# A change to a kernel

A Trainium2 kernel in Tile. Each change is traced through the code before it is run; then its result is given, and at the end why.

## The inputs

From the reference program:

~~~python
kernel_name = 'mk_xattn_seq_d2_seqx_r4_242e9b'
~~~

The reference program's inputs, by name, type and shape:

~~~text
x: float32 [2, 1024, 256]
ctx_1024: float32 [2, 64, 256]
mask_BxS2_ik0: int32 [2, 64]
L0_xattn_sa_ln_g: float32 [256]
L0_xattn_sa_ln_b: float32 [256]
L0_xattn_sa_in_w: float32 [768, 256]
L0_xattn_sa_in_b: float32 [768]
L0_xattn_sa_out_w: float32 [256, 256]
L0_xattn_sa_out_b: float32 [256]
L0_xattn_ca_q_ln_g: float32 [256]
L0_xattn_ca_q_ln_b: float32 [256]
L0_xattn_ca_kv_ln_g: float32 [256]
L0_xattn_ca_kv_ln_b: float32 [256]
L0_xattn_ca_in_w: float32 [768, 256]
L0_xattn_ca_in_b: float32 [768]
L0_xattn_ca_out_w: float32 [256, 256]
L0_xattn_ca_out_b: float32 [256]
L0_xattn_moe_ln_g: float32 [256]
L0_xattn_moe_ln_b: float32 [256]
L0_xattn_router_w: float32 [8, 256]
L0_xattn_router_b: float32 [8]
L0_xattn_e_fc1_w: float32 [8, 1024, 256]
L0_xattn_e_fc1_b: float32 [8, 1024]
L0_xattn_e_fc2_w: float32 [8, 256, 1024]
L0_xattn_e_fc2_b: float32 [8, 256]
L1_xattn_ln0_w: float32 [256]
L1_xattn_ln0_b: float32 [256]
L1_xattn_qkv_w: float32 [768, 256]
L1_xattn_sa_proj_w: float32 [256, 256]
L1_xattn_ln1_w: float32 [256]
L1_xattn_ln1_b: float32 [256]
L1_xattn_q_w: float32 [256, 256]
L1_xattn_k_w: float32 [256, 256]
L1_xattn_v_w: float32 [256, 256]
L1_xattn_ca_proj_w: float32 [256, 256]
L1_xattn_ln2_w: float32 [256]
L1_xattn_ln2_b: float32 [256]
L1_xattn_fc1_w: float32 [1024, 256]
L1_xattn_fc1_b: float32 [1024]
L1_xattn_fc2_w: float32 [256, 1024]
L1_xattn_fc2_b: float32 [256]
~~~

## The kernel

This version passes the check below. Parts that the changes do not touch are left out, as marked.

~~~python
import math
from contextlib import ExitStack
import concourse.bass as bass
import concourse.tile as tile
from concourse import mybir
from concourse.masks import make_identity
from concourse._compat import with_exitstack
F32 = mybir.dt.float32
F32R = mybir.dt.float32r
I32 = mybir.dt.int32
U32 = mybir.dt.uint32
AF = mybir.ActivationFunctionType
ALU = mybir.AluOpType
AX = mybir.AxisListType
PSUM = bass.MemoryType.PSUM
ENG = mybir.EngineType
P = 128
B, S, D, H, DH = 2, 1024, 256, 16, 16
SK = 64
E, DFF = 8, 1024
NT = B * S // P
TB = S // P
SCALE = 0.25
EPS = 1e-5
GUESS = 0x5F3759DF
LEAD = 10
CELL = 3.3
RATE = (1.05, 1.0)
VW = 18
NK = 5
# ... lines 31 to 38 stand in the diff
WIDE = D + 4
LNS = ["sa", "cq", "ckv", "moe", "ln0", "ln1", "ln2"]
C_LN = {n: 4 * i for i, n in enumerate(LNS)}
C_Q = [28 + 8 * i for i in range(4)]
C_K = [32 + 8 * i for i in range(4)]
C_LOW = 136
C_IOTA = 60
C_BASE = 68
C_TOK = 76
C_FILL = 92
C_SLOT = 100
C_TILE = 123
C_RB = 131
# ... lines 52 to 58 stand in the diff
W_O, W_V, W_Q, W_K = 0, 512, 1024, 1536
NSELF = 2048
X_Q, NCROSS = 512, 1024
X_K, X_V, NCTX = 0, 512, 1024
W_B1, W_1, W_2, W_B2 = 0, 8, 2056, 4104
NFF = 4360
class Task:
    def __init__(self, steps, cost, first=-99, last=None, mark=None, after=(), rank=0, light=False):
        self.steps, self.left, self.first, self.light = steps, cost, first, light
        self.soft, self.last = last is None, 9999 if last is None else last
        self.mark, self.after, self.rank = mark, after, rank
class Stream:
    def __init__(self, rate):
        self.tasks, self.made, self.rate = [], set(), rate
    def add(self, steps, cost, **k):
        self.tasks.append(Task(steps, cost, **k))
    def advance(self, t, cell=0):
        cost, wait = next(t.steps, None), None
# ... lines 77 to 80 left out
        if cost is None:
            self.tasks.remove(t)
            self.made.add(t.mark)
        elif cost <= 0.0:
            t.first = max(t.first, cell + max(1, math.ceil(-cost / CELL)))
        else:
            t.left -= cost
            if wait is not None:
                t.first = max(t.first, cell + max(1, math.ceil(wait / CELL)))
            if done:
                self.tasks.remove(t)
                self.made.add(t.mark)
        return cost
    def steady(self, cell, most):
        spent = 0.0
        for t in sorted((t for t in self.tasks if t.light), key=lambda t: -t.rank):
            if spent < most and t.first <= cell and self.made.issuperset(t.after):
# ... lines 98 to 111 left out
        most, cost = self.rate, 0.0
# ... lines 113 to 122 left out
        assert mark in self.made, mark
    def rest(self, later, cell, mark=None):
        now, ready = 0.0, {t: (t.first - cell) * CELL for t in self.tasks}
        while (self.tasks or later) and (mark is None or mark not in self.made):
# ... lines 127 to 158 left out
):
    nc = tc.nc
    const = ctx.enter_context(tc.tile_pool(name="const", bufs=1))
    wpool = ctx.enter_context(tc.tile_pool(name="wpool", bufs=1))
    small = ctx.enter_context(tc.tile_pool(name="small", bufs=2))
# ... lines 164 to 168 left out
    free = list(range(8))
# ... lines 170 to 175 left out
    cols = const.tile([P, NCOL], F32, name="cols")
    def load_x(t, n):
        nc.sync.dma_start(out=x_sb[:, t : t + n, :], in_=x_view[:, t : t + n, :])
    weights = {}
    def load_attention(i):
        of, n, tag = (cross_w, NCROSS, "wc") if i % 2 else (self_w, NSELF, "ws")
        weights[i] = wpool.tile([P, n], F32, tag=tag, name=f"w_att{i}")
# ... lines 183 to 206 left out
    ones = const.tile([P, P], F32, name="ones")
# ... lines 208 to 240 left out
        for _ in range(3):
# ... lines 242 to 257 left out
    def center(src, pair, held, tag, pool=small):
# ... lines 259 to 267 left out
    def turned(xns):
        i, tp = bank()
        tp = tp.rearrange("p (k n) -> p k n", k=2)
# ... lines 271 to 274 left out
    def affine(dst, i, tp, ln):
        c = C_LN[ln]
        for k in range(2):
            nc.scalar.activation(
                dst[:, k, :], tp[:, k, :], AF.Identity,
                bias=cols[:, c + 2 + k : c + 3 + k], scale=cols[:, c + k : c + k + 1],
            )
        free.append(i)
    def norm_task(first, nt, ln, dst, tag, pool=small, held=None, engine=None):
# ... lines 284 to 289 left out
        for t0 in range(0, nt, 2):
# ... lines 291 to 293 left out
            i, tp = turned(xns)
            affine(dst[:, :, t0 * P : (t0 + 2) * P], i, tp, ln)
            yield 1.0, 1.8
    def norm_pairs(first, nt, ln, dst, tag, arrive):
# ... lines 298 to 310 left out
        for n in range(nt // 2):
# ... lines 312 to 315 left out
            i, tp = turned(center(src, (2 * n, 2 * n + 1), (mv, rs), tag))
# ... lines 317 to 387 left out
    def self_attention(layer, tail, heads, arrive, extra, when_ready, beside=None):
# ... lines 389 to 392 left out
        def results_pool():
            side = {"side": "right"} if layer else {}
            return tail.enter_context(tc.tile_pool(name=f"opool{layer}", bufs=2, **side))
        def weights_pool():
            return pools.enter_context(tc.tile_pool(name=f"qpool{layer}", bufs=1, side="right"))
        if layer == 0:
            opool = results_pool()
        vpool = (tail if layer else pools).enter_context(
            tc.tile_pool(name=f"vpool{layer}", bufs=2)
# ... lines 402 to 407 left out
        stage, turn, beginning = [mixture.spare], [0, 1], ExitStack()
# ... lines 409 to 418 left out
        xT, V, ot, sums, acc = {}, {}, {}, {}, {}
# ... lines 420 to 424 left out
        def x_turned(b):
            xT[b] = vpool.tile([P, 2, S], F32, tag="xT", name=f"xT_{names}{b}", bufs=1)
            return xT[b]
        held = []
# ... lines 429 to 474 left out
        def project_heads(b, pair, blk, at, bias, to):
# ... lines 476 to 488 left out
            hi, lo = parts[:, 0], parts[:, 1]
# ... lines 490 to 503 left out
        def keys(b, pair):
            parts = k_parts[4 * layer + 2 * b + pair]
            for blk in range(2):
                to = parts[:, :, 512 * blk : 512 * (blk + 1)]
                yield from project_heads(b, pair, blk, W_K, C_K[att], to)
            yield -2.5
            for g in range(2):
                k = 4 * b + 2 * pair + g
                def load(k=k, g=g):
                    nc.sync.dma_start(
                        out=KS[k % NK].bitcast(F32),
                        in_=parts[:, 64 * g : 64 * (g + 1)].rearrange("l p s -> p l s"),
                    )
                when_free(8 * (k + 4 - NK) + 8 if k >= NK else -99, load)
        def queries(b, qh, pair):
# ... lines 519 to 522 left out
            for g in range(2):
                def load(g=g):
                    for part in range(2):
                        rows = parts[part, 64 * g : 64 * (g + 1)]
                        nc.sync.dma_start(
                            out=QS[2 * pair + g][part].bitcast(F32),
                            in_=rows.unsqueeze(1).to_broadcast([64, 2, 512]),
                        )
                when_free(8 * (h + g - 3) if h >= 4 else -99, load)
        def twice():
            t = staged(1).rearrange("p (n d) -> p n d", d=P)
            for g in range(2):
                for n, at in enumerate((W_Q, W_K)):
                    for k in range(2):
                        lo = at + k * D + 64 * g
# ... lines 538 to 542 left out
        def first_group(g, ws):
# ... lines 544 to 558 left out
            hi, whole = [staged(0)[:, 512 * n : 512 * (n + 1)] for n in range(2)]
            bias = cols[:, C_TWICE + 4 + 2 * layer + g : C_TWICE + 5 + 2 * layer + g]
# ... lines 561 to 574 left out
        def add_heads(b, qh, pair):
            h = 8 * b + 4 * qh + 2 * pair
            last = 8 * h - LEAD - 8
# ... lines 578 to 596 left out
        def finish(h, cell):
# ... lines 598 to 600 left out
            if layer == 0 and h >= 8 * B - 2:
                if g == 3:
                    stream.add(
                        side_by_side([acc.pop(h - 1), acc.pop(h)], ot[b, qh][:, 1, :]), 2.0,
                        mark="compact", rank=80,
# ... lines 606 to 614 left out
            if g % 2 == 1:
                by = opool.tile([P, 512], F32, tag="by", name=f"by_{names}{h}", bufs=1)
# ... lines 617 to 621 left out
                late = 3 + 2 * slow
# ... lines 623 to 659 left out
        def project(b, qh, after=()):
# ... lines 661 to 667 left out
        def score(kind, cell, j):
# ... lines 669 to 672 left out
            if kind == "a":
# ... lines 674 to 676 left out
                to = mx[h][:, qc, j, kh : kh + 1]
# ... lines 678 to 692 left out
        def scores(lanes):
# ... lines 694 to 696 left out
            while any(lanes):
                done = []
                for lane, now in zip(lanes, at):
# ... lines 700 to 707 left out
                    last = now[0] == len(products)
# ... lines 709 to 718 left out
                if wave == 3 or not any(lanes):
                    half = len(emptied) // 2
# ... lines 721 to 730 left out
        def collect(h):
            at = reduced[0] if reduced[0] in free else free[-1]
            top = banks[:, at, :16].rearrange("p (c j) -> p c j", c=4)
            hi, lo = [spread[h % 2][:, :, n::32] for n in range(2)]
            both = mx.pop(h)
# ... lines 736 to 770 left out
        def begin():
# ... lines 772 to 903 left out
    def context_task(layer, w, c, pool):
# ... lines 905 to 909 left out
        if layer == 0:
# ... lines 911 to 913 left out
            i, tp = turned(xns)
            affine(kv, i, tp, "ckv")
        else:
            i, tp = turned([src(t) for t in range(B)])
# ... lines 918 to 933 left out
        for u in range(2):
            for g in range(2):
                bias = C_K[att] + 2 * u + g
# ... lines 937 to 954 left out
        for u in range(2):
            half = slice(SK * u, SK * (u + 1))
# ... lines 957 to 963 left out
    def cross_tasks(stream, layer, n, pool, first):
# ... lines 965 to 968 left out
        held = {}
        def norm():
            xT = held["xT"] = pool.tile([P, 2, 512], F32, tag="cx", name=f"xT_{name}")
# ... lines 972 to 974 left out
        before = [(m, n - 1) for m in ("cross", "asked")] if n > 0 else ["context"]
        stream.add(norm(), 2.0, mark=("cnorm", n), after=before[1:], first=first,
            rank=67 if layer == 0 else 40, light=True)
# ... lines 978 to 981 left out
        stream.add(
            weigh(layer, b, pool, w, name, held), 13.5,
            mark=("weighed", n), after=[("asked", n)], rank=30, light=True,
# ... lines 985 to 989 left out
    def ask(layer, pool, w, name, held):
        att = 2 * layer + 1
        yield -1.4
        xT = held["xT"]
# ... lines 994 to 1009 left out
    def weigh(layer, b, pool, w, name, held):
        kbd, vbd = kbds[layer], vbds[layer]
        q = held["ot"]
        shape = [P, 4 * 2, SK]
        less, pts, whole_scores = {}, {}, set()
        whole = maxima[0]
        def scores(g, n):
            got = [(r, *bank()) for r in (2 * n, 2 * n + 1)]
            masked = layer == 1 and not maxima[0]
            for t in range(4):
# ... lines 1020 to 1028 left out
                for r, _, p in got:
                    rows = slice(32 * r, 32 * r + 32)
# ... lines 1031 to 1045 left out
        def subtract(sc, src, engine, tag):
# ... lines 1047 to 1053 left out
        def mask(g, r):
            if (g, r) in whole_scores:
                sc = less[g, r].rearrange("p (c k) -> p c k", k=SK)
                row = mask_f[:, b * SK : (b + 1) * SK].unsqueeze(1).to_broadcast(shape)
# ... lines 1058 to 1132 left out
        held.update(division=None if whole else division)
# ... lines 1134 to 1140 left out
        if whole:
# ... lines 1142 to 1156 left out
            for now in cells:
                for step, *args in now:
                    step(*args)
                us = sum(costs.get(step, 0.0) for step, *_ in now)
                if us and now is cells[-1]:
# ... lines 1162 to 1164 left out
                elif now is not cells[-1]:
# ... lines 1166 to 1184 left out
    def share(w, name, first, held):
        if held["division"]:
            yield -2.6
            held["division"](1)
            yield 0.55
        yield -1.2
        for t0 in range(0, 4, 2):
            for cost in project_task(held["ot"], w, first + t0, t0, 2):
# ... lines 1193 to 1199 stand in the diff
    def fill(t, n):
        half = t[:, 4 * (n % 2) : 4 * (n % 2) + 4, :]
        if n < 2:
            nc.gpsimd.memset(half[:, :, :], 0.0)
            nc.gpsimd.memset(half[:, :, D + M_E0], -1.0)
            nc.gpsimd.tensor_scalar(
                half[:, :, D + M_TOK], cols[:, C_FILL : C_FILL + 4], 512.0 * n, None, ALU.add
            )
        nc.sync.dma_start(
            out=sorted_rows[512 * n : 512 * n + 512, :].rearrange("(p n) c -> p (n c)", n=4),
            in_=half.rearrange("p n c -> p (n c)"),
        )
    def dispatch_task(unit, pool, counted):
# ... lines 1213 to 1215 left out
        mv, rs = yield from statistics(src, 4, name)
        xd = pool.tile([P, 4, WIDE], F32, tag="dx", name=f"xd_{name}")
        for t in range(4):
            if t == 2 and maxima[0]:
                yield 0.0
            helper().tensor_scalar(
                xd[:, t, :D], src(t), mv[:, t, 0:1], rs[:, t : t + 1], ALU.subtract, ALU.mult
            )
        lg = small.tile([P, 4, E], F32, tag="lg", name=f"lg_{name}")
        yield -5.0 if maxima[0] else -1.8
        hT = pool.tile([P, 2, 512], F32, tag="dh", name=f"hT_{name}")
        for t0 in range(0, 4, 2):
            i, tp = turned([xd[:, t0 + n, :D] for n in range(2)])
            affine(hT[:, :, t0 * P : (t0 + 2) * P], i, tp, "moe")
# ... lines 1230 to 1237 left out
        nc.scalar.activation(lT[:E, :], pl[:E, :], AF.Identity, bias=cols[:E, C_RB : C_RB + 1])
# ... lines 1239 to 1249 left out
        shape = [P, 4, E]
# ... lines 1251 to 1253 left out
        for k in range(2):
# ... lines 1255 to 1258 left out
            first = small.tile([P, 4], F32, tag="first", name=f"first_{name}{k}")
# ... lines 1260 to 1267 left out
        h0, h1 = [h.rearrange("p t e -> p e t") for h in hots]
        chosen = small.tile([P, E, 4], F32, tag="chosen", name=f"chosen_{name}")
        upto = small.tile([P, E, 4], F32, tag="upto", name=f"upto_{name}")
        before = small.tile([P, E, 4], F32, tag="before", name=f"before_{name}")
# ... lines 1272 to 1309 left out
        nc.vector.tensor_tensor(xd[:, :, D + M_G1], ga[:, 1, :], ga[:, 0, :], ALU.mult)
        nc.vector.tensor_copy(xd[:, :, D + M_TOK], cols[:, C_TOK + 4 * unit : C_TOK + 4 * unit + 4])
        yield 0.6
        yield -1.5
        at = small.tile([P, 2, 4], U32, tag="at", name=f"at_{name}")
        for k in range(2):
            mine = small.tile([P, 4, E], F32, tag="mine", name=f"mine_{name}{k}")
            nc.vector.tensor_tensor(mine, hots[k], place.rearrange("p e t -> p t e"), ALU.mult)
# ... lines 1318 to 1320 left out
        for t in range(4):
            for k in range(2):
                apart(
                    "sorted",
                    nc.gpsimd.indirect_dma_start(
                        out=sorted_rows[:, :],
                        out_offset=bass.IndirectOffsetOnAxis(ap=at[:, k, t : t + 1], axis=0),
# ... lines 1328 to 1332 left out
    def expert_tiles(name, least):
        i, pn = bank()
        nc.tensor.matmul(pn[:, :E], lhsT=ones, rhs=inside, start=True, stop=True)
        got = []
        for n, more in enumerate(least):
            count = small.tile([P, E], F32, tag="count", name=f"count_{name}{n}")
            nc.vector.tensor_scalar(count, pn[:, :E], more, None, ALU.add)
            has = small.tile([P, E, E], F32, tag="has", name=f"has_{name}{n}", bufs=1)
            nc.vector.tensor_tensor(
                has,
                count.unsqueeze(2).to_broadcast([P, E, E]),
                cols[:, C_TILE : C_TILE + E].unsqueeze(1).to_broadcast([P, E, E]),
                ALU.is_gt,
            )
            nt = const.tile([P, E], F32, name=f"nt_{name}{n}")
            nc.vector.tensor_reduce(nt, has, AX.X, ALU.add)
# ... lines 1349 to 1375 stand in the diff
            )
# ... lines 1377 to 1385 stand in the diff
            yield -0.9
            nc.vector.tensor_tensor(over, over, end.unsqueeze(1).to_broadcast(shape), ALU.mult)
            nc.vector.tensor_reduce(row, over, AX.X, ALU.add)
            nc.vector.tensor_tensor(row, number, row, ALU.subtract)
            yield -0.9
            nc.vector.tensor_scalar(row, row, begin[:, 0:1], 256.0, ALU.add, ALU.mult)
# ... lines 1392 to 1409 stand in the diff
    class Mixture:
        def __init__(self, slotw, epool):
            self.slotw, self.epool = slotw, epool
            self.caps = []
            self.spare = const.tile([P, W_2], F32, name="spare")
            self.w, self.done, self.ready = ({}, {}), [0, 0], (set(), set())
            self.xs = {}
            self.places, self.ends = [], []
            self.turned = self.nrows = 0
# ... lines 1419 to 1426 stand in the diff
                places.at[0:1, i, n : n + 1],
                engines=[engine],
                min_val=0,
# ... lines 1430 to 1444 stand in the diff
            if half == 0 and s % 3 == 0:
                w = self.spare
# ... lines 1447 to 1456 stand in the diff
                    self.load_rows(0)
                    self.load_weights(0, 0)
                return
            while len(self.xs) < min(self.nrows, self.turned + 3, self.end):
                self.load_rows(len(self.xs))
            known = min(self.ends[-1] if self.ends else 0, self.end)
            most += min(len(w) for w in self.w)
            for s in range(min(known, most)):
                for half in range(2):
                    if s == len(self.w[half]) and s < self.done[half] + 3 - half:
                        self.load_weights(s, half)
        def did(self, s, half):
            self.ready[half].add(s)
# ... lines 1470 to 1512 stand in the diff
                        nc.tensor.matmul(
                            ph[:, n, :], lhsT=w[:, at : at + P], rhs=xT[:, k, :],
                            start=(k == 0), stop=(k == 1),
                        )
# ... lines 1517 to 1539 stand in the diff
                    nc.tensor.matmul(
                        py,
                        lhsT=h1[:, f, h * P : (h + 1) * P],
                        rhs=w[:, f * D : (f + 1) * D],
                        start=(f == 0),
                        stop=(f == 7),
                    )
                    if f < 7 and f % (8 // steps) == 8 // steps - 1:
                        yield 3.5 / steps
                nc.vector.scalar_tensor_tensor(
                    ys[:, h, :], py, gate[:, h : h + 1], b2[:, h, :], ALU.mult, ALU.add
                )
                free.append(i)
                apart(
                    "results",
                    nc.gpsimd.indirect_dma_start(
                        out=results[:, :],
                        out_offset=bass.IndirectOffsetOnAxis(ap=to[:, h : h + 1], axis=0),
                        in_=ys[:, h, :],
# ... lines 1559 to 1565 stand in the diff
            last = units == len(NFULL)
            had = self.places[-1].tiles if self.places else None
            end = NSLOT if last else NFULL[units]
# ... lines 1569 to 1577 stand in the diff
            yield from places.make(pool, f"{units}", n, had, caps, last)
            self.places.append(places)
            self.ends.append(end)
            yield 0.3
            yield -3.0
            self.load(1)
        def rows(self, units):
            self.nrows = NSLOT if units == len(NFULL) else NFULL[units]
            self.load()
            yield -5.0
        def slot(self, s):
            xT, to, gate = self.turn(s)
            yield 0.8
            yield -1.4
            h1 = self.hidden(s)
            yield from self.first(s, xT, h1)
            yield -1.6
            yield from self.second(s, h1, to, gate, steps=2)
        def run(self, lo, hi):
            turned, held = self.next or self.turn(lo), None
            if not self.next:
                yield 0.8
                yield -1.4
            for s in range(lo, hi):
                xT, to, gate = turned
                h1 = self.hidden(s)
# ... lines 1604 to 1627 stand in the diff
            nc.sync.dma_start(
                out=y[:, k], in_=results[r : r + 2 * P, :].rearrange("(t p) d -> p t d", p=P)
            )
    def add_results(y, n, engines):
        xb = x_sb[:, 2 * n : 2 * n + 2, :]
        engines[0].tensor_tensor(y[:, 0], y[:, 0], y[:, 1], ALU.add)
        engines[1].tensor_tensor(xb, xb, y[:, 0], ALU.add)
    def forward_norm(blk, pool, made, ready):
        hT = ready[blk] = pool.tile([P, 2, 512], F32, tag="fx", name=f"hT_f{blk}", bufs=2)
        (w2,) = made[1:]
        yield from norm_task(4 * blk, 4, "ln2", hT, f"f{blk}", engine=nc.gpsimd)
        add_bias(4 * blk, 4, w2[:, W_B2 - W_2 : W_B2 - W_2 + D])
    def forward_task(blk, ready, w1, w2, pool):
        hT = ready[blk]
        name = f"f{blk}"
        h1 = pool.tile([P, 8, 512], F32, tag="fh", name=f"h1_{name}")
        for f in range(8):
            i, ph = bank()
            for k in range(2):
                at = W_1 + k * DFF + f * P
                nc.tensor.matmul(
                    ph, lhsT=w1[:, at : at + P], rhs=hT[:, k, :], start=(k == 0), stop=(k == 1)
                )
            nc.scalar.activation(h1[:, f, :], ph, AF.Gelu, bias=w1[:, W_B1 + f : W_B1 + f + 1])
            free.append(i)
            yield 1.72
        for t0 in range(0, 4, 2):
            i, py = bank()
            py = py.rearrange("p (h d) -> p h d", d=D)
            for n in range(2):
                t = t0 + n
                for f in range(8):
                    nc.tensor.matmul(
                        py[:, n, :],
                        lhsT=h1[:, f, t * P : (t + 1) * P],
# ... lines 1663 to 1677 left out
    def block(layer, tail, heads=None, beside=None):
# ... lines 1679 to 1687 left out
        made, ys, ready = [], [], {}
# ... lines 1689 to 1692 left out
        def extra(stream, vpool, at_cell):
            if layer == 0:
                t = vpool.tile([P, 8, WIDE], F32, tag="v", name="fill")
                nfill = NROWS // 512
                for n in range(nfill):
                    at_cell(n + 2, lambda n=n: fill(t, n))
                at_cell(nfill + 2, lambda: stream.made.add("filled"))
                stream.add(
                    context_task(layer, *context_load(layer, pools["cpool"]), pools["cpool"]), 9.0,
                    last=30, mark="context", light=True,
                )
            else:
                at_cell(104, lambda: made.extend(forward_weights(vpool)))
                stream.made.add("context")
                ys.extend(
                    vpool.tile([P, 2, 2, 2, D], F32, tag="v", name=f"y{i}") for i in range(3)
                )
                for n in range(4):
                    load_results(ys[n // 2][:, n % 2], n)
                def second_batch(n0):
                    for n in range(n0, n0 + 2):
                        load_results(ys[2][:, n % 2], n)
                    for n in range(n0, n0 + 2):
                        add_results(ys[2][:, n % 2], n, (nc.gpsimd, nc.gpsimd))
                    if n0 == 6:
                        stream.made.add("arrived")
                at_cell(0, lambda: second_batch(4))
                at_cell(3, lambda: second_batch(6))
        def when_ready(b, qh, stream, cell):
            n = 2 * b + qh
            cross_tasks(stream, layer, n, pools["cpool"], cell + 1)
            if layer == 0:
                stream.add(
                    dispatch_task(n, pools["dpool"], lambda: stream.made.add(("counted", n))), 7.0,
                    mark=("dispatch", n),
# ... lines 1728 to 1748 left out
        return stream, later, made, ready
    def forward_weights(pool):
        w1 = pool.tile([P, W_2], F32, tag="xT", name="w_ff1", bufs=1)
        nc.sync.dma_start(out=w1, in_=ff_w[E, :, :W_2])
        w2 = pool.tile([P, NFF - W_2], F32, tag="v", name="w_ff2")
        nc.sync.dma_start(out=w2, in_=ff_w[E, :, W_2:])
        return w1, w2
    tail = ExitStack()
    slots = ExitStack()
    slotw, epool = [], []
    mixture = Mixture(slotw, epool)
    stream, later, _, _ = block(0, tail)
# ... lines 1761 to 1763 left out
    for n in range(2):
        epool.append(
            slots.enter_context(tc.tile_pool(name=f"epool{n}", bufs=2 - n, side="right"))
        )
    slotw.append(slots.enter_context(tc.tile_pool(name="slotw", bufs=2, side="right")))
    mixture.load()
    for units in range(2, 5):
        if units > 2:
            stream.add(
                mixture.find(units), 0.3, mark=("found", units), rank=65,
                after=[("counted", units - 1), ("found", units - 1)],
            )
            stream.add(
                mixture.rows(units), 0.0, mark=("rows", units), rank=75,
                after=[("found", units), ("dispatch", units - 1)],
            )
    for s in range(NFULL[-1]):
        units = next(u for u in range(4) if s < NFULL[u])
        stream.add(
            mixture.slot(s), 14.4, mark=("slot", s), rank=10 - s,
            after=[("rows", units)] + ([("slot", s - 2)] if s > 1 else []),
        )
    with ExitStack() as passing:
        xpool = passing.enter_context(tc.tile_pool(name="xpool", bufs=1))
        stream.add(
            context_task(1, *context_load(1, xpool), xpool), 6.0, mark="context1", rank=-20
        )
        stream.rest(later, 64 * B + 2)
    tail.close()
    hpool = ctx.enter_context(tc.tile_pool(name="hpool", bufs=1))
# ... lines 1794 to 1810 stand in the diff
        w1, w2 = made
        fpool = tail.enter_context(tc.tile_pool(name="fpool", bufs=1, side="right"))
        for blk in range(4):
            if blk > 1:
                stream.add(
                    forward_norm(blk, fpool, made, ready), 3.0, mark=("ready", blk),
                    after=[("cross", blk)], rank=40,
                )
            stream.add(
                forward_task(blk, ready, w1, w2, fpool), 28.0, mark=("forward", blk),
                after=[("ready", blk)] + ([("forward", blk - 1)] if blk else []),
            )
        stream.rest(later, 64 * B + 2)
def _layout(inputs):
    import numpy as np
    a = {k: np.asarray(v) for k, v in inputs.items()}
    l0 = {k[len("L0_xattn_") :]: v for k, v in a.items() if k.startswith("L0_xattn_")}
    l1 = {k[len("L1_xattn_") :]: v for k, v in a.items() if k.startswith("L1_xattn_")}
    f32 = np.float32
    def plain(w):
        n = w.shape[0]
        return w.T.reshape(-1, P, n).transpose(1, 0, 2).reshape(P, -1)
    def join(*parts):
        return np.concatenate(parts, axis=1)
    s_in, c_in = np.split(l0["sa_in_w"], 3), np.split(l0["ca_in_w"], 3)
    s_in1 = np.split(l1["qkv_w"], 3)
    self_w = np.stack(
# ... lines 1838 to 1842 left out
    cross_w = np.stack(
# ... lines 1844 to 1848 left out
    ctx_w = np.stack(
# ... lines 1850 to 1858 left out
    ff_w = np.stack(
        [
            np.concatenate(
                [b1.reshape(8, P).T, plain(u), plain(v), np.broadcast_to(b2, (P, D))], axis=1
# ... lines 1863 to 1866 left out
    cols = np.zeros((P, NCOL), f32)
# ... lines 1868 to 1876 left out
    for n, (g, b) in lns.items():
        cols[:, C_LN[n] : C_LN[n] + 2] = g.reshape(2, P).T
        cols[:, C_LN[n] + 2 : C_LN[n] + 4] = b.reshape(2, P).T
    s_b = np.split(l0["sa_in_b"], 3)
    c_b = np.split(l0["ca_in_b"], 3)
    cols[:, C_Q[0] : C_Q[0] + 2] = s_b[0].reshape(2, P).T
    cols[:, C_K[0] : C_K[0] + 2] = s_b[1].reshape(2, P).T
    of = [(np.arange(P) // DH % 2 == u).astype(f32) for u in range(2)]
    cols[:, C_Q[1] : C_Q[1] + 2] = c_b[0].reshape(2, P).T
    for u in range(2):
        cols[:, C_U + u] = of[u]
        cols[:, C_K[1] + 2 * u : C_K[1] + 2 * u + 2] = c_b[1].reshape(2, P).T * of[u][:, None]
    cols[:, C_LOW] = -1.0 * (np.arange(P) % 2)
    for n, bias in enumerate(s_b[:2]):
        for g in range(2):
            cols[:, C_TWICE + 4 * n + g] = np.repeat(bias[64 * g : 64 * (g + 1)], 2)
    cols[:, C_VB : C_VB + 2] = s_b[2].reshape(2, P).T
    cols[:, C_VB + 2 : C_VB + 4] = c_b[2].reshape(2, P).T
    cols[:, C_IOTA : C_IOTA + E] = np.arange(E, dtype=f32)
# ... lines 1896 to 1902 stand in the diff
    for u in range(2):
        for c in range(4):
            picks[SK * u : SK * (u + 1), O_SUM + 6 + 8 * c + u] = 1.0
    for j in range(4):
        for d in range(DH):
            picks[32 * j + d, O_ROWS + DH * j + d] = 1.0
        for half in range(2):
            for c in range(4):
                picks[32 * j + DH, O_PART + 32 * half + 8 * c + 4 * half + j] = 1.0
# ... lines 1912 to 1915 left out
    return {
        "x": a["x"].reshape(B * S, D),
        "ctx": a["ctx_1024"],
        "mask": a["mask_BxS2_ik0"].reshape(1, B * SK),
# ... lines 1920 to 1922 left out
        "att_b": np.stack([l0["sa_out_b"], l0["ca_out_b"]]),
        "ff_w": ff_w,
        "router_w": l0["router_w"].T.reshape(2, P, E).transpose(1, 0, 2),
        "tri": np.triu(np.ones((P, P), f32), 1),
        "cols": cols,
        "picks": picks,
    }
def kernel(**inputs):
# ... lines 1931 to 1933 left out
    from concourse import mybir as _mybir
    from concourse.bass_utils import run_bass_kernel_spmd as _run
    nc = _bacc.Bacc("TRN2", target_bir_lowering=False, num_devices=1)
    arrays, args = {}, []
    for name, a in _layout(inputs).items():
        a = _np.ascontiguousarray(a)
        arrays[f"in_{name}_dram"] = a
        args.append(
            nc.dram_tensor(
                f"in_{name}_dram", a.shape, _mybir.dt.from_np(a.dtype), kind="ExternalInput"
            ).ap()
        )
    args.append(
        nc.dram_tensor("out_0_dram", (B * S, D), _mybir.dt.float32, kind="ExternalOutput").ap()
# ... lines 1948 to 1952 left out
~~~

## The check

Each version is built for the chip and then run in the instruction-level simulator with its race detector on. The run must end, and the outputs must be finite and agree with the reference within bounds. A version can fail by a data race, a semaphore race, a deadlock, NaN or inf, wrong values, a read of memory that it has not written, or a refusal by the build. The simulator fills memory that was never written with NaN and refuses most reads of bytes that still belong to an earlier tile. Tile gives a tile its slot at its first write; tiles of one tag take their slots in the order in which the code first writes them, while other ready work may be reordered; a deadlock over slots is found when the kernel is built. The race detector takes semaphore waits and drains, with what follows from them, as order. Queue order serves between TensorE's matmuls and transposes, except in the row-tile case below; on another engine it does not order a compute instruction's write after an earlier compute instruction's read, whatever the distance. It also counts as data races, when nothing orders them, two engines on one PSUM bank and 32-partition quadrant, reads included; two matmuls from different row tiles of one tiling mode into one bank and quadrant; and two Pool instructions in which different Q7 cores both read or both write the same 16 partitions, the cores being counted from each operand's start partition. A wait on an engine's compute instruction covers its earlier compute instructions. Most reads of SBUF or PSUM bytes last written under another tensor's name are refused, padding included.

## Change 1, to the kernel above

~~~diff
--- before.py
+++ after.py
@@ -31,8 +31,12 @@
 NPAIR = 2 * B * 2 * 2
 NSLOT = 2 * B * S // 256 + E - 1
 NFIRST = 2 * S // 256 + E - 1
+NMID = 2 * S // 256 + E // 2
+NBIG = NFIRST
 NEVEN = 2 * B * S // 256 + E // 2
 NFULL = [max(0, -(-(2 * 512 * u - E * 255) // 256)) for u in range(4)]
+NSHIFT = NFIRST - NMID
+NJOB = NSLOT + NSHIFT + NEVEN - NBIG
 PART = B * S
 NROWS = 18 * 1024
 M_TOK, M_E0, M_G0, M_G1 = range(4)
@@ -52,7 +56,8 @@
 C_VB = 132
 C_U = 137
 C_TWICE = 139
-NCOL = 147
+C_SHIFT = 147
+NCOL = 168
 O_SUM, O_HEAD = 512, 0
 O_ROWS, O_PART = 552, 616
 NPICK = 680
@@ -1193,7 +1198,7 @@
                 yield (cost, None, True) if t0 else cost
     inside = const.tile([P, E], F32, name="inside")
     sorted_rows = tc.dram_tile([NROWS, WIDE], F32, name="sorted_rows")
-    results = tc.dram_tile([2 * B * S + 1024 * NSLOT, D], F32, name="results")
+    results = tc.dram_tile([2 * B * S + 1024 * NJOB, D], F32, name="results")
     def apart(group, ins):
         tc.declare_no_dep(ins.ins, group=group, reason="distinct rows")
         tc.add_to_no_dep_group(group, ins.ins)
@@ -1349,27 +1354,45 @@
             got.append(nt)
         free.append(i)
         return got
-    FULL, ANY = -255.0, 0.0
+    FULL, OVER, ANY = -255.0, -128.0, 0.0
     class Places:
         def make(self, pool, name, n, had, caps, last):
-            shape = [P, n, 2 * E]
-            begin = pool.tile([P, 2 * E + 1], F32, tag="begin", name=f"begin_{name}", bufs=1)
-            end = pool.tile([P, 2 * E], F32, tag="end", name=f"end_{name}", bufs=1)
+            m = len(caps) * E
+            if last:
+                n += NSHIFT
+            shape = [P, n, m]
+            begin = pool.tile([P, m + 1], F32, tag="begin", name=f"begin_{name}", bufs=1)
+            end = pool.tile([P, m], F32, tag="end", name=f"end_{name}", bufs=1)
             if had is None:
                 nc.vector.memset(begin[:, :E], 0.0)
             else:
                 nc.vector.tensor_copy(begin[:, :E], had)
-            nc.vector.tensor_tensor(begin[:, E : 2 * E], caps[0], begin[:, :E], ALU.max)
-            nc.vector.memset(begin[:, 2 * E :], 0.0)
-            nc.vector.tensor_copy(end[:, :E], begin[:, E : 2 * E])
-            nc.vector.tensor_copy(end[:, E:], caps[-1])
+            for i, cap in enumerate(caps[:-1]):
+                nc.vector.tensor_tensor(
+                    begin[:, E * (i + 1) : E * (i + 2)], cap, begin[:, E * i : E * (i + 1)], ALU.max
+                )
+            nc.vector.memset(begin[:, m:], 0.0)
+            nc.vector.tensor_copy(end[:, : m - E], begin[:, E:m])
+            nc.vector.tensor_copy(end[:, m - E :], caps[-1])
             yield -0.9
-            upto = pool.tile([P, 2 * E], F32, tag="ntu", name=f"ntu_{name}", bufs=1)
-            nc.vector.tensor_tensor(upto, end, begin[:, : 2 * E], ALU.subtract)
-            nc.vector.tensor_tensor_scan(upto, ones[:, : 2 * E], upto, 0.0, ALU.mult, ALU.add)
+            upto = pool.tile([P, m], F32, tag="ntu", name=f"ntu_{name}", bufs=1)
+            nc.vector.tensor_tensor(upto, end, begin[:, :m], ALU.subtract)
+            nc.vector.tensor_tensor_scan(upto, ones[:, :m], upto, 0.0, ALU.mult, ALU.add)
             nc.vector.tensor_tensor(end, end, begin[:, 1:], ALU.subtract)
             over = pool.tile(shape, F32, tag="over", name=f"over_{name}", bufs=1)
             number = cols[:, C_SLOT : C_SLOT + n]
+            if last:
+                self.more = const.tile([P, 2], I32, name=f"more_{name}")
+                more = pool.tile([P, 2], F32, tag="more", name=f"moref_{name}", bufs=1)
+                late = more[:, 0:1]
+                nc.vector.tensor_scalar(
+                    late, upto[:, E - 1 : E], float(NMID - NFULL[-1]), None, ALU.is_gt
+                )
+                number = pool.tile([P, n], F32, tag="number", name=f"number_{name}", bufs=1)
+                nc.vector.scalar_tensor_tensor(
+                    number, cols[:, C_SHIFT : C_SHIFT + n], late, cols[:, C_SLOT : C_SLOT + n],
+                    ALU.mult, ALU.add,
+                )
             nc.vector.tensor_tensor(
                 over, number.unsqueeze(2).to_broadcast(shape), upto.unsqueeze(1).to_broadcast(shape),
                 ALU.is_ge,
@@ -1377,9 +1400,12 @@
             self.who = const.tile([P, n], F32, name=f"who_{name}")
             yield -0.9
             row = pool.tile([P, n], F32, tag="row", name=f"row_{name}", bufs=1)
+            past = pool.tile([P, n], F32, tag="past", name=f"past_{name}", bufs=1)
             nc.vector.tensor_reduce(self.who, over, AX.X, ALU.add)
-            nc.vector.tensor_scalar(row, self.who, float(E), -float(E), ALU.is_ge, ALU.mult)
-            nc.vector.tensor_tensor(self.who, self.who, row, ALU.add)
+            nc.vector.tensor_copy(past, self.who)
+            for i in range(1, len(caps)):
+                nc.vector.tensor_scalar(row, past, float(E * i), -float(E), ALU.is_ge, ALU.mult)
+                nc.vector.tensor_tensor(self.who, self.who, row, ALU.add)
             self.at = const.tile([P, 2, n], I32, name=f"at_{name}")
             nc.vector.tensor_scalar(row, self.who, float(E - 1), None, ALU.min)
             nc.vector.tensor_copy(self.at[:, 0, :], row)
@@ -1392,18 +1418,27 @@
             nc.vector.scalar_tensor_tensor(
                 row, self.who, float(PART), row, ALU.mult, ALU.add
             )
+            nc.vector.tensor_scalar(row, row, float(NROWS - 256), None, ALU.min)
             nc.vector.tensor_copy(self.at[:, 1, :], row)
             yield -0.9
             if last:
-                self.used = const.tile([P, 1], I32, name=f"used_{name}")
-                nc.vector.tensor_copy(self.used, upto[:, 2 * E - 1 :])
+                rest = more[:, 1:2]
+                nc.vector.scalar_tensor_tensor(
+                    rest, upto[:, m - 1 :], -float(NEVEN - NBIG), upto[:, 2 * E - 1 : 2 * E],
+                    ALU.add, ALU.max,
+                )
+                nc.vector.scalar_tensor_tensor(
+                    rest, late, -float(NSHIFT), rest, ALU.mult, ALU.add
+                )
+                nc.vector.tensor_scalar(
+                    rest, rest, -float(NBIG - NFULL[-1]), 0.0, ALU.add, ALU.max
+                )
+                nc.vector.tensor_copy(self.more, more)
                 return
             self.tiles = const.tile([P, E], F32, name=f"tiles_{name}")
             nc.vector.tensor_scalar(upto, upto, float(n), None, ALU.min)
             nc.vector.tensor_copy(end, upto)
-            nc.vector.tensor_tensor(
-                end[:, 1:], end[:, 1:], upto[:, : 2 * E - 1], ALU.subtract
-            )
+            nc.vector.tensor_tensor(end[:, 1:], end[:, 1:], upto[:, : m - 1], ALU.subtract)
             nc.vector.tensor_tensor(self.tiles, end[:, :E], end[:, E:], ALU.add)
             if had is not None:
                 nc.vector.tensor_tensor(self.tiles, self.tiles, had, ALU.add)
@@ -1419,8 +1454,15 @@
             self.end = NEVEN
             self.next = None
         def place(self, s):
+            s, _, _ = self.job(s)
+            if s >= NSLOT:
+                return self.places[-1], s - NSLOT + NMID - NFULL[-1]
             g = next(g for g, end in enumerate(self.ends) if s < end)
-            return self.places[g], s - (self.ends[g - 1] if g else 0)
+            return self.places[g], s - (self.ends[g - 1] if g else 0) + NSHIFT * (s >= NMID)
+        def job(self, s):
+            if s >= NSLOT + NSHIFT:
+                return s - NSLOT - NSHIFT + NBIG, P, 1
+            return s, 0, 1 if NBIG <= s < NEVEN else 2
         def number(self, s, i, top, engine=ENG.SP):
             places, n = self.place(s)
             return nc.values_load(
@@ -1430,15 +1472,23 @@
                 max_val=top,
                 skip_runtime_bounds_check_because="made from counts that add up to 4096",
             )
+        def fetch_rows(self, s, xs):
+            _, lo, n = self.job(s)
+            row = self.number(s, 1, NROWS - 256)
+            rows = sorted_rows[bass.ds(row, 256), :].rearrange("(c p) n -> p c n", p=P)
+            nc.sync.dma_start(out=xs[:, :n], in_=rows[:, lo // P : lo // P + n])
+        def fetch_weights(self, s, half, w):
+            n = NFF - W_2 if half else W_2
+            e = self.number(s, 0, E - 1)
+            of = ff_w[bass.ds(e, 1)].rearrange("o p n -> (o p) n")
+            for lo, hi in ((0, n // 2), (n // 2, n)):
+                nc.sync.dma_start(out=w[:, lo:hi], in_=of[:, W_2 * half + lo : W_2 * half + hi])
         def load_rows(self, s):
             if s == 0:
                 xs = const.tile([P, 2, WIDE], F32, name="xs_0")
             else:
                 xs = self.epool[0].tile([P, 2, WIDE], F32, tag="xs", name=f"xs_{s}", bufs=3)
-            row = self.number(s, 1, NROWS - 256)
-            nc.sync.dma_start(
-                out=xs, in_=sorted_rows[bass.ds(row, 256), :].rearrange("(c p) n -> p c n", p=P)
-            )
+            self.fetch_rows(s, xs)
             self.xs[s] = xs
         def load_weights(self, s, half):
             n = NFF - W_2 if half else W_2
@@ -1447,10 +1497,7 @@
             else:
                 w = self.slotw[0].tile([P, n], F32, tag=f"w{half}", name=f"w{half}_slot{s}")
             self.w[half][s] = w
-            e = self.number(s, 0, E - 1)
-            of = ff_w[bass.ds(e, 1)].rearrange("o p n -> (o p) n")
-            for lo, hi in ((0, n // 2), (n // 2, n)):
-                nc.sync.dma_start(out=w[:, lo:hi], in_=of[:, W_2 * half + lo : W_2 * half + hi])
+            self.fetch_weights(s, half, w)
         def load(self, most=NSLOT):
             if not self.slotw:
                 if self.nrows and not self.xs:
@@ -1470,43 +1517,47 @@
             while self.done[half] in self.ready[half]:
                 self.done[half] += 1
             self.load()
-        def turn(self, s):
-            xs = self.xs[s]
-            self.turned += 1
+        def turn(self, s, xs=None):
+            if xs is None:
+                xs = self.xs[s]
+                self.turned += 1
             places, n = self.place(s)
+            nh = self.job(s)[2]
+            xs = xs[:, :nh]
             i, tp = bank()
-            tp = tp.rearrange("p (k n) -> p k n", k=2)
+            tp = tp[:, : 2 * nh * P].rearrange("p (k n) -> p k n", k=2)
             for k in range(2):
-                for h in range(2):
+                for h in range(nh):
                     nc.tensor.transpose(
                         tp[:, k, h * P : (h + 1) * P], xs[:, h, k * P : (k + 1) * P], ident
                     )
-            xT = self.epool[0].tile([P, 2, 256], F32, tag="xsT", name=f"xsT_{s}")
+            xT = self.epool[0].tile([P, 2, 256], F32, tag="xsT", name=f"xsT_{s}")[:, :, : nh * P]
             affine(xT, i, tp, "moe")
-            other = small.tile([P, 2], F32, tag="other", name=f"other_{s}")
+            other = small.tile([P, 2], F32, tag="other", name=f"other_{s}")[:, :nh]
             nc.vector.tensor_scalar(
                 other, xs[:, :, D + M_E0], places.who[:, n : n + 1], None, ALU.not_equal
             )
-            to = small.tile([P, 2], U32, tag="to", name=f"to_{s}", bufs=4)
-            tof = small.tile([P, 2], F32, tag="tof", name=f"tof_{s}")
+            to = small.tile([P, 2], U32, tag="to", name=f"to_{s}", bufs=4)[:, :nh]
+            tof = small.tile([P, 2], F32, tag="tof", name=f"tof_{s}")[:, :nh]
             nc.vector.scalar_tensor_tensor(
                 tof, other, float(B * S), xs[:, :, D + M_TOK], ALU.mult, ALU.add
             )
-            none = small.tile([P, 2], F32, tag="none", name=f"none_{s}")
+            none = small.tile([P, 2], F32, tag="none", name=f"none_{s}")[:, :nh]
             nc.vector.tensor_scalar(
                 none, xs[:, :, D + M_E0], 0.0, 1024.0 * s, ALU.is_lt, ALU.mult
             )
             nc.vector.tensor_tensor(to, tof, none, ALU.add)
-            gate = small.tile([P, 2], F32, tag="gate", name=f"gate_{s}", bufs=4)
+            gate = small.tile([P, 2], F32, tag="gate", name=f"gate_{s}", bufs=4)[:, :nh]
             nc.vector.tensor_tensor(gate, xs[:, :, D + M_G1], xs[:, :, D + M_G0], ALU.subtract)
             nc.vector.tensor_tensor(gate, gate, other, ALU.mult)
             nc.vector.tensor_tensor(gate, gate, xs[:, :, D + M_G0], ALU.add)
             return xT, to, gate
-        def first(self, s, xT, h1):
-            w = self.w[0][s]
+        def first(self, s, xT, h1, w=None):
+            again, w = w is not None, self.w[0][s] if w is None else w
+            rows = P * self.job(s)[2]
             for f0 in range(0, 8, 2):
                 i, ph = bank()
-                ph = ph.rearrange("p (h n) -> p h n", n=256)
+                ph = ph.rearrange("p (h n) -> p h n", n=256)[:, :, :rows]
                 for n in range(2):
                     for k in range(2):
                         at = W_1 + k * DFF + (f0 + n) * P
@@ -1517,23 +1568,24 @@
                 for n in range(2):
                     f = f0 + n
                     nc.scalar.activation(
-                        h1[:, f, :], ph[:, n, :], AF.Gelu, bias=w[:, W_B1 + f : W_B1 + f + 1]
+                        h1[:, f, :rows], ph[:, n, :], AF.Gelu, bias=w[:, W_B1 + f : W_B1 + f + 1]
                     )
                 free.append(i)
-                if f0 == 6:
+                if f0 == 6 and not again:
                     self.did(s, 0)
-                yield 1.8
+                yield 1.8 * rows / 256
         def hidden(self, s):
             return self.epool[0].tile([P, 8, 256], F32, tag="h1", name=f"h1_s{s}")
-        def second(self, s, h1, to, gate, steps=1):
-            w = self.w[1][s]
+        def second(self, s, h1, to, gate, steps=1, w=None):
+            again, w = w is not None, self.w[1][s] if w is None else w
+            nh = self.job(s)[2]
             ys = self.epool[0].tile([P, 2, D], F32, tag="ys", name=f"ys_{s}")
             b2 = self.epool[0].tile([P, 2, D], F32, tag="b2", name=f"b2_{s}")
-            for h in range(2):
+            for h in range(nh):
                 nc.vector.tensor_scalar(
                     b2[:, h, :], w[:, W_B2 - W_2 : W_B2 - W_2 + D], gate[:, h : h + 1], None, ALU.mult
                 )
-            for h in range(2):
+            for h in range(nh):
                 i, py = bank()
                 py = py[:, :D]
                 for f in range(8):
@@ -1559,7 +1611,7 @@
                         in_offset=None,
                     ),
                 )
-                if h == 1:
+                if h == nh - 1 and not again:
                     self.did(s, 1)
                 yield 3.5 / steps
         def find(self, units):
@@ -1569,9 +1621,9 @@
             n = end - (self.ends[-1] if self.ends else 0)
             if units == 2:
                 self.caps = expert_tiles("2", (FULL, ANY))
-                caps = self.caps[:1]
+                caps = 2 * self.caps[:1]
             else:
-                caps = [self.caps[last], *expert_tiles(f"{units}", (ANY if last else FULL,))]
+                caps = [self.caps[last], *expert_tiles(f"{units}", (OVER, ANY) if last else (FULL,))]
             yield -0.9
             pool = self.epool[1] if self.epool else const
             places = Places()
@@ -1604,24 +1656,39 @@
                 for n, cost in enumerate(self.first(s, xT, h1)):
                     if n == 1 and s + 1 < NEVEN:
                         turned = self.next = self.turn(s + 1)
-                        cost += 0.8
+                        cost += 0.4 * self.job(s + 1)[2]
                     yield cost
                 if held is not None:
                     yield from self.second(*held)
                 held = (s, h1, to, gate)
             yield -1.6
             yield from self.second(*held)
+        def extra(self, n, top, jobs, weights, rows):
+            used = nc.values_load(
+                self.places[-1].more[0:1, n : n + 1], min_val=0, max_val=top,
+                skip_runtime_bounds_check_because="made from counts that add up to 4096",
+            )
+            with tc.If(used > 0):
+                w, xs = [self.w[half][weights] for half in range(2)], self.xs[rows]
+                for s in jobs:
+                    self.fetch_rows(s, xs)
+                    for half in range(2):
+                        self.fetch_weights(s, half, w[half])
+                    xT, to, gate = self.turn(s, xs)
+                    h1 = self.hidden(s)
+                    for _ in self.first(s, xT, h1, w[0]):
+                        pass
+                    for _ in self.second(s, h1, to, gate, w=w[1]):
+                        pass
+                if rows >= self.turned:
+                    self.fetch_rows(rows, xs)
+                    for half in range(2):
+                        self.fetch_weights(weights, half, w[half])
+        def more_first(self):
+            self.extra(0, 1, range(NSLOT, NSLOT + NSHIFT), NMID, NMID + 1)
         def others(self):
-            used = nc.values_load(
-                self.places[-1].used[0:1, 0:1], min_val=0, max_val=NSLOT - NFULL[-1],
-                skip_runtime_bounds_check_because="made from counts that add up to 4096",
-            )
-            with tc.If(used > NEVEN - NFULL[-1]):
-                self.end = NSLOT
-                self.load()
-                for s in range(NEVEN, NSLOT):
-                    for _ in self.slot(s):
-                        pass
+            jobs = [*range(NSLOT + NSHIFT, NJOB), *range(NEVEN, NSLOT)]
+            self.extra(1, NSLOT, jobs, NEVEN - 1, NEVEN - 1)
     def load_results(y, n):
         for k in range(2):
             r = k * B * S + 2 * n * P
@@ -1794,17 +1861,18 @@
     load_attention(2)
     load_attention(3)
     heads = make_heads(hpool, 1)
-    for _ in mixture.run(NFULL[-1], NFIRST):
+    for _ in mixture.run(NFULL[-1], NMID):
         pass
+    mixture.more_first()
     def beside(begin, begin_scores, next_heads):
         both = Stream(0.0)
         both.add(begin(), 30.0, mark="headed", rank=50)
         both.add(begin_scores(), 10.0, mark="begun", rank=50, after=["headed"])
         both.add(next_heads(), 5.2, mark="next", rank=40, after=["headed"])
-        both.add(mixture.run(NFIRST, NEVEN), 72.0, mark="slots")
+        both.add(mixture.run(NMID, NEVEN), 79.0, mark="slots")
         both.rest({}, 0)
+        mixture.others()
         ready_for_exp()
-        mixture.others()
         slots.close()
     with ExitStack() as tail:
         stream, later, made, ready = block(1, tail, heads, beside)
@@ -1896,7 +1964,11 @@
     cols[:, C_BASE : C_BASE + E] = PART * np.arange(E, dtype=f32)
     cols[:, C_TOK : C_TOK + NT] = P * np.arange(NT)[None, :] + np.arange(P)[:, None]
     cols[:, C_FILL : C_FILL + 4] = B * S + 4 * np.arange(P)[:, None] + np.arange(4)[None, :]
-    cols[:, C_SLOT : C_SLOT + NSLOT] = np.arange(NSLOT, dtype=f32)
+    n = NMID - NFULL[-1]
+    numbers = np.arange(NSLOT - NFULL[-1], dtype=f32)
+    late = np.concatenate([numbers[: n + NSHIFT], numbers[n:]])
+    cols[:, C_SLOT : C_SLOT + len(late)] = late
+    cols[:, C_SHIFT + n + NSHIFT : C_SHIFT + len(late)] = NSHIFT
     cols[:, C_TILE : C_TILE + E] = 256 * np.arange(E, dtype=f32)
     cols[:E, C_RB] = l0["router_b"]
     picks = np.zeros((P, NPICK), f32)
~~~

### Trace

1. Hunks in order.
   - Constants: NMID, NBIG, NSHIFT and NJOB are new, and NCOL becomes 168.
   - `results` grows to 1024·NJOB filler rows.
   - `Places.make`: width m = len(caps)·E, n + NSHIFT when last; tiles `more`, `number`, `past`; a clamp on row; `more` replaces `used`.
   - `place`, `job`, `fetch_rows`, `fetch_weights`: slots map to positions, and some jobs cover half a tile.
   - `turn`, `first`, `second`: widths follow nh; w and xs can be passed in.
   - `find`: three caps when last.
   - `extra`, `more_first`, `others`: tc.If blocks that reuse loaded tiles.
   - Driver: run(5,12), more_first, run(12,20), and others now before ready_for_exp.
   - `_layout`: new C_SLOT and C_SHIFT columns.

2. Numbers. NSLOT = 23, NFIRST = NBIG = 15, NMID = 12, NEVEN = 20. NFULL = [0,0,1,5], NSHIFT = 3, NJOB = 23+3+5 = 31. `numbers` has 18 entries and n = 7, so `late` is 0..9 followed by 7..17, which is 21 entries. C_SLOT covers 100..120, below C_TILE at 123. C_SHIFT covers 147..167, inside NCOL. The shift of 3 starts at column 10. The columns fit.

3. Does each tile number run exactly once? run(5,12) takes positions 0..6. Jobs 23, 24 and 25 take `s - 23 + 12 - 5`, which is 7, 8, 9. Slot 12 goes to 12-5+3 = 10 and slot 22 to 20, the last of n = 21. With late = 0 position 10 holds number 7 and jobs 23..25 are skipped. With late = 1 it holds 10 and jobs 23..25 do 7..9. No number is lost or doubled.

4. Does `more_first` complete the first batch? Segment 1 is the first batch's remaining tiles. With 15 such tiles at least 7 are full ones, and 5 of those were already taken, leaving 10; with 12 tiles at least 4 were taken, leaving at most 8. Positions 0..9 suffice. The flag tests upto[E-1] > 7, exactly the case in which run(5,12) is short.

5. Widths in `make`. When last, m = 24: begin is [P,25], and end takes begin[8:24] plus caps[-1]. Sums end−begin[next] telescope, so row = number − upto[j−1] + begin[j]. For `past` = 24, i = 1 and i = 2 each subtract 8, giving who = 8. For units 2, `2 * self.caps[:1]` gives m = 16 with an empty second segment; units 3 also has 16, so `end[:, :E] + end[:, E:]` still matches.

6. Is a row out of range possible? Past the end, row = 16384 + 256·(number − total). Number reaches 20 and total is at least 11, so 18688 would exceed 18176; `float(NROWS - 256), None, ALU.min` clamps it. All those rows are filler.

7. Half tiles. OVER = -128 counts tiles with more than 128 rows. Slots 15..19 fetch `rows[:, 0:1]`. Their tiles need a second half only if the count through OVER exceeds 10 + 3·late. `rest` = max(T−5, T_over) − 3·late − 10, clamped at 0, which is positive exactly then or when T exceeds 15 + 3·late. In that case jobs 26..30 map through `job` to slots 15..19 with lo = P, and 20..22 follow. Its maximum is about 8, under top = 23.

8. Result rows. A filler row lands at 4096..5119 + 1024·s; job 30 ends at 35839 and `results` has 35840 rows. Filler tokens repeat every 1024 rows, so 256 neighbours differ. Job 26 uses 26·1024 and not 15·1024, hence the `apart` declaration remains true.

9. Initialization of new tiles. `more[:, 0]` is written by is_gt and `more[:, 1]` by `rest` before `tensor_copy(self.more, more)`. `number` is wholly written before is_ge. `past` is a copy of who. All are VectorE fp32 SBUF operations, and `late` is a [P,1] pointer scalar, a form that the Trainium skill's VectorE page allows. Tile orders the chain.

10. Half shapes. With nh = 1, tp[:, :256] becomes [P,2,128]. xT is cut to 128, and affine's dst[:, k, :] agrees. ph[:, n, :128] receives rhs of 128, and h1[:, f, :128] is written; second reads only h = 0. xs[:, 1] is not fetched for slots 15..19 and not read either, because `xs = xs[:, :nh]`. No unwritten byte is read. A matmul output stays inside one bank, and the two groups in ph run one after the other.

11. Which buffers does `more_first` borrow? After run(5,12), turned = 13 through turn(12). `load` reaches min(nrows, 16, 20), so xs 13, 14 and 15 occupy the three buffers. Weights: done = 12 on both halves; half 0 has 12, 13, 14 (12 % 3 = 0, so the spare) and half 1 has 12, 13. Thus w[.][12] and xs[13] exist. The block overwrites them, and 13 >= 13 makes it fetch rows 13 and weights 12 again before it ends. Slot 12's rows were already turned. The untaken branch leaves the originals.

12. Slots inside that block. xsT has two buffers; xsT_12 is held in `self.next` and read only after the If. Jobs 23, 24 and 25 each need one. Could 24 wait for xsT_12 for ever? Slots are given at first write from a free pool, so 24 can take 23's buffer after its matmuls. Only strict rotation would block. `to` and `gate` have four buffers for 12, 23, 24 and 25. h1 and ys have two, with none held across the block.

13. `others`. Weights 19 and xs 19 are the last tiles loaded, since `end` stays 20; no later tile takes their buffers. turned = 20, so nothing is fetched again. 19 % 3 = 1, hence the spare is untouched. slots.close() still follows. `ready_for_exp` and `bank` are left out, so whether free banks are short at the moved call cannot be seen; a job asks for one bank at a time.

14. Does the spare clash with layer 1's staging? Its lines are left out. Earlier, slots 15 and 18 used the spare beside the same tasks; now 12 does too, so the overlap is of the same sort but starts with another slot. No printed line shows a clobber.

15. Space: `over` grows 1152 to 2016 bytes, cols by 84, and the small tiles by a few hundred; the total cannot be formed.

16. Weighing: mapping, clamp, filler rows and refetch all close. The riskiest access is xsT_24 while xsT_12 is held, closed by allocation from the free pool; after it stands the refetch under `if rows >= self.turned`. The forecast is that the version passes, with residual risk in SBUF space, unseen staging and slot allocation inside the If.

Verdict before the run: it passes the check (chance of passing: 75 in 100).

### Result

The version deadlocked.

~~~text
DeadlockException: Deadlock detected!
Tile xsT_23_8588 (needed by I-8569, BassTileConditionalBlock from kernel.py::1671) is waiting for a slot of tag 'xsT' of pool 'epool0' (bufs=2); only 1 of that tag's slots is held (by xsT_12_8456), but this control-flow block can't start until as many are free as its body uses.
If the tiles on a line above must be live at the same time, raise bufs= for their tag or give some of them another tag.
  line 2021, in kernel: with _tile.TileContext(nc) as tc:
~~~

## Trying a fix

The conditional block whose first new tile is xsT_23 needs both `xsT` slots of epool0 (bufs=2) free, but xsT_12 holds one. `run(NFULL[-1], NMID)` reaches s = 11, passes `s + 1 < NEVEN` and stores `turn(12)` in `self.next`. Only `run(NMID, NEVEN)`, after the block, reads it, so its release waits for code behind the block. Jobs 23, 24 and 25 write three `xsT` tiles, which use both slots. Step 12 considered reuse inside the block, not this demand at its start. The change set the fault off by placing `more_first` between the runs. No `xsT` may stay live there: look-ahead must end at `hi`, and nothing stale may stay in `self.next`. More buffers would cost 2048 bytes a partition each. `others` follows a finished run.

~~~diff
--- before.py
+++ after.py
@@ -1655,6 +1655,6 @@
                 h1 = self.hidden(s)
                 for n, cost in enumerate(self.first(s, xT, h1)):
-                    if n == 1 and s + 1 < NEVEN:
-                        turned = self.next = self.turn(s + 1)
+                    if n == 1 and s + 1 < hi:
+                        turned = self.turn(s + 1)
                         cost += 0.4 * self.job(s + 1)[2]
                     yield cost
~~~

Slots 5 to 11 are then finished before the block, so both `xsT` slots can come free; `to` and `gate` are not held either. `turned` is 12, rows 12 to 14 are loaded, and the block restores rows 13 and weights 12. The second run turns 12 itself and needs one bank at its start. No space is added. Unseen scheduling, the staging in `spare` and faults hidden behind the deadlock remain the risk. Chance of passing: 80 in 100.

The patched version passed the check.

The pass confirms that ending the look-ahead at `hi` cures the fault for the check; the patched version was not run on a chip. It gives up the turning ahead at one place: slot 12 is now turned after the block, inside `run(NMID, NEVEN)`. Turning ahead within each run stays. `self.next` now stays None, so its tests are dead code. The try's "No `xsT` may stay live there" holds here only for fewer than four buffers, since the body writes three: the message also offers a larger `bufs=` or another tag, and the printed lines do not show whether the space allows either.

## Why change 1 failed

The deciding rule comes from the message: a conditional block claims, before it starts, as many slots of a tag as its body uses, so a tile that is read only behind the block cannot be allowed to hold one of them. In the passing kernel the printed block of this kind, in `others`, followed a run to NEVEN. There `s + 1 < NEVEN` stopped the turning ahead, so no xsT tile was held.

On a chip. The build stops while the instructions are being ordered, so no program exists and nothing reaches a chip.

The trace in hindsight. Step 12 went wrong. It saw that xsT_12 is held across the block, then wrote "so 24 can take 23's buffer after its matmuls. Only strict rotation would block." It assumed that reuse inside a conditional body lets the block start with one free slot, where the need had to be counted for the block as a whole. Printed code gives the count: tag `xsT` has no `bufs=` of its own, and epool0 has `2 - n` = 2. The same count clears `to` and `gate` in the failing version: bufs=4, one held, three used.

Step 16 rested on that false closing. In the patched version step 11's `turned` = 13 becomes 12; the test `if rows >= self.turned` still holds, so rows 13 are still fetched again.

To carry over. When a change puts a Tile control-flow block, such as a `tc.If`, between a tile's write and its last read, count per tag the slots the body uses (never more than bufs, since its tiles may share them) plus those held across it by tiles that the body does not use, and compare the sum with bufs. Reuse inside the body does not let it start with fewer.
